# A change to a kernel

A Trainium2 kernel in raw Bass. Each change is traced through the code before it is run; then its result is given, and at the end why.

## The inputs

From the reference program:

~~~python
kernel_name = 'mk_decoder_postln_d2_seqx_r8_881eb0'
~~~

The reference program's inputs, by name, type and shape:

~~~text
x: float32 [4, 512, 128]
ctx_1024: float32 [4, 77, 128]
L0_attn_w_q: float32 [16, 128, 64]
L0_attn_w_k: float32 [16, 128, 64]
L0_attn_w_v: float32 [16, 128, 64]
L0_attn_w_o: float32 [1024, 128]
L0_xattn_wq: float32 [128, 128]
L0_xattn_bq: float32 [128]
L0_xattn_wk: float32 [128, 128]
L0_xattn_bk: float32 [128]
L0_xattn_wv: float32 [128, 128]
L0_xattn_bv: float32 [128]
L0_xattn_wo: float32 [128, 128]
L0_xattn_bo: float32 [128]
L0_ffn_auxfree_bias: float32 [8]
L0_ffn_router_w: float32 [8, 128]
L0_ffn_w1: float32 [8, 128, 128]
L0_ffn_w2: float32 [8, 128, 128]
L1_attn_W_q: float32 [128, 128]
L1_attn_b_q: float32 [128]
L1_attn_W_k: float32 [128, 128]
L1_attn_b_k: float32 [128]
L1_attn_W_v: float32 [128, 128]
L1_attn_b_v: float32 [128]
L1_attn_W_o: float32 [128, 128]
L1_attn_b_o: float32 [128]
L1_xattn_Wq: float32 [128, 1024]
L1_xattn_Wkv: float32 [128, 2048]
L1_xattn_Wo: float32 [1024, 128]
L1_xattn_ln1_w: float32 [128]
L1_xattn_ln1_b: float32 [128]
L1_xattn_ln2_w: float32 [128]
L1_xattn_ln2_b: float32 [128]
L1_ffn_up: float32 [8, 256, 128]
L1_ffn_gate: float32 [8, 256, 128]
L1_ffn_down: float32 [8, 128, 256]
L1_ffn_router: float32 [8, 128]
L1_ffn_w_up_s: float32 [256, 128]
L1_ffn_w_gate_s: float32 [256, 128]
L1_ffn_w_down_s: float32 [128, 256]
~~~

## The kernel

This version passes the check below. Parts that the changes do not touch are left out, as marked.

~~~python
from contextlib import ExitStack
import concourse.bass as bass
from concourse import mybir
F32 = mybir.dt.float32
F32R = mybir.dt.float32r
U32 = mybir.dt.uint32
ALU = mybir.AluOpType
ACT = mybir.ActivationFunctionType
AX = mybir.AxisListType.X
P = 128
BATCH = 4
T = 512
TT = T // P
CTX = 77
HEADS = 16
DH = 64
INNER = HEADS * DH
NC = INNER // P
DB = P // HEADS
EXP = 8
HID = 256
KEYS = T + CTX
KPAD = 592
KPIECE = KPAD // 2
TILES = HEADS * TT
CPAD = CTX + 1
EPS = 1e-5
TH = T // HEADS
QK_IN = 16 * 4 * 5
def build(nc, a):
    with ExitStack() as ctx:
        def sb(name, shape, dt=F32):
            return ctx.enter_context(nc.sbuf_tensor(name, shape, dt))
        def sem(name):
            return ctx.enter_context(nc.semaphore(name))
        signals = []
        def sig(name):
            signals.append(sem(name))
            return signals[-1]
        def sigs(tag, names):
            return {n: sig(f"{n}_{tag}") for n in names.split()}
        ps = ctx.enter_context(nc.psum_tensor("ps", [P, 8, 512], F32))
        pair = [ps[:, 2 * i:2 * i + 2, :].rearrange("p b c -> p (b c)") for i in range(3)]
        OB, YB = ps[:, 6, :], ps[:, 7, :]
        ident, tok_eye, spread = sb("ident", [P, P]), sb("tok_eye", [P, TH]), sb("spread", [P, 4, P])
        head_mask, expert_no = sb("head_mask", [P, HEADS]), sb("expert_no", [P, EXP])
        neg_half = sb("neg_half", [P, TT])
        G = {n: (sb(f"g{n}_h", [P, HEADS, P], F32R), sb(f"g{n}_l", [P, HEADS, P], F32R)) for n in "AE"}
        split_w = {n: (sb(n + "_h", [P, w], F32R), sb(n + "_l", [P, w], F32R)) for n, w in
                   (("wvA", INNER), ("wvE", INNER), ("wqB", P), ("w1C", EXP * P), ("rC", EXP), ("wD", 3 * P), ("rF", EXP))}
        plain_w = {n: sb(n, s) for n, s in
                   (("woA", [P, NC, P]), ("woE", [P, NC, P]), ("wkB", [P, P]), ("wvB", [P, P]), ("woB", [P, P]),
                    ("w2C", [P, EXP, P]), ("woD", [P, P]), ("gateF", [P, EXP + 1, HID]), ("upF", [P, EXP + 1, HID]),
                    ("downF", [P, EXP + 1, 2, P]))}
        bqB, bkB, bD, lnE = sb("bqB", [P, 1]), sb("bkB", [P, 1]), sb("bD", [P, 3]), sb("lnE", [P, 4])
        rows_w = {n: sb(n, [P, w]) for n, w in (("bvB", P), ("boB", P), ("boD", P), ("biasC", EXP))}
        x_in, c_in, cz, cT = sb("x_in", [P, TT, P]), sb("c_in", [P, P]), sb("cz", [P, P]), sb("cT", [P, CTX])
        x0, x1, res = sb("x0", [P, TT, P]), sb("x1", [P, TT, P]), sb("res", [P, TT, P])
# ... lines 59 to 61 left out
        negm, sums, rec, diag = (sb(n, [P, TILES]) for n in ("negm", "sums", "rec", "diag"))
# ... lines 63 to 66 left out
        AW, RW = 13056, 8192
        arena, arena_r = sb("arena", [P, AW]), sb("arena_r", [P, RW], F32R)
        def parts(base, *widths):
            at, out = 0, []
            for w in widths:
                out.append(base[:, at:at + w])
                at += w
            assert at <= base.shape[1], at
            return out
        raw = parts(arena, *[h.shape[1] for h, _ in split_w.values()], *[HEADS * P] * 4)
        raw_qk = [r.rearrange("p (h d) -> p h d", h=HEADS) for r in raw[len(split_w):]]
        V, *rest = parts(arena, 5 * INNER, *[T] * (NC - 1), *[KEYS] * 3, *[5 * P] * 4)
        V = V.rearrange("p (k n) -> p k n", k=5)
        ZT = rest[0:NC - 1] + [res[:].rearrange("p t d -> p (t d)")]
        pr, ptf = rest[NC - 1:NC + 2] + [key32[:, 0:KEYS]], rest[NC + 2:]
        pt = [v.rearrange("p (k q) -> p k q", k=5) for v in ptf]
        xT_in = arena[:, 5 * INNER:5 * INNER + T]
        ys = parts(arena_r, *[T] * 8)
        y_h, y_l = ys[0:4], ys[4:8]
        kb_h, kb_l, qb_h, qb_l = parts(arena_r, HEADS * CPAD, HEADS * CPAD, T, T)
        kb = [v.rearrange("p (h j) -> p h j", h=HEADS) for v in (kb_h, kb_l)]
        q32, pb0, pb1, pbt0, pbt1, k32, khB, klB, v_b, aoB, aoT = parts(
            arena, T, HEADS * CTX, HEADS * CTX, HEADS * P, HEADS * P, CTX, CTX, CTX, P, T, T)
        pb = [v.rearrange("p (h j) -> p h j", h=HEADS) for v in (pb0, pb1)]
        pbt = [v.rearrange("p (h q) -> p h q", h=HEADS) for v in (pbt0, pbt1)]
        h0, h1, silu0, silu1 = parts(arena, 2 * T, 2 * T, T, T)
        ht = [v.rearrange("p (c t) -> p c t", c=2) for v in (h0, h1)]
        silu = [silu0, silu1]
        QW = HEADS * P
        qk_parts = parts(arena_r, QW, QW, QW, QW)
        qs = [v.rearrange("p (c t) -> p c t", c=HEADS) for v in qk_parts[0:2]]
        ks = [v.rearrange("p (e c t) -> p e c t", e=4, c=HEADS) for v in qk_parts[2:4]]
        ex0, ex1, dg, qd, kd, vT, ovT, rr, *qk_hl = parts(arena, 4 * 640, 4 * 640, 4 * P, T, T, T, T, 4 * T, T, T, T, T)
        ex, dg, rr = [ex0, ex1], dg.rearrange("p (i q) -> p i q", i=4), rr.rearrange("p (i t) -> p i t", i=4)
        qk_scratch = nc.dram_tensor("qk_scratch", [4, P, T], F32, kind="Internal").ap()
        w_in, w_hi, w_lo = sem("weights_in"), sem("weights_hi"), sem("weights_lo")
        g_mm, g_hi, g_lo, const_ok = sem("g_product"), sem("g_hi"), sem("g_lo"), sem("constants_set")
        loaded, stored = sig("batch_loaded"), sig("out_stored")
        vstep = sig("vector_step")
        var_ok, rstd_ok, xn_ok = sig("variance_ready"), sig("rstd_ready"), sig("x_ready")
        xt_mm, xh_ok, xl_ok = sig("xT_product"), sig("xT_hi"), sig("xT_lo")
        key_ok = sig("keys_scaled")
        att = {n: sigs(n, "v_mm v_act v_dve y_mm y_hi y_lo score negmax prob norm tr pt pv z proj")
               for n in "AE"}
        B_ = sigs("B", "qkv q kb v score sub prob tr pt_act pt_dve pv ao aot_mm aot proj")
        C_ = sigs("C", "route gin gexp up act down acc")
        D_ = sigs("D", "zero qkv split scratch qk0 qk1 qk2 qk3 score negmax prob mask dsum r spread ov proj")
        F_ = sigs("F", "route up silu h down acc")
        loads = [(ident[:], a["ident"]), (tok_eye[:], a["tok_eye"]), (spread[:], a["spread"]),
                 (head_mask[:], a["head_mask"]), (expert_no[:], a["expert_no"])]
        loads += [(raw_qk[i][0:DH], a[n]) for i, n in enumerate(("wqA", "wkA", "wqE", "wkE"))]
        loads += [(raw[i], a[n]) for i, n in enumerate(split_w)]
        loads += [(t[:], a[n]) for n, t in plain_w.items()]
        loads += [(bqB[:], a["bqB"]), (bkB[:], a["bkB"]), (bD[:], a["bD"]), (lnE[:], a["lnE"])]
        loads += [(t[:], a[n].partition_broadcast(P)) for n, t in rows_w.items()]
        W_ALL = 16 * len(loads)
        def head_and_rows(i):
            return 2 * (i // (2 * TT)) + i % 2, i % (2 * TT) // 2
# ... lines 125 to 127 left out
        def _(sp):
            for dst, src in loads:
                sp.dma_start(dst, src).then_inc(w_in, 16)
        @block.gpsimd
        def _(pool):
            nc.gpsimd.memset(neg_half[:], -0.5).then_inc(const_ok, 1)
        @block.tensor
        def _(pe):
            pe.wait_ge(w_in, W_ALL)
            for i, n in enumerate("AE"):
                for h in range(HEADS):
                    pe.matmul(ps[:, 4 * i + h // 4, P * (h % 4):P * (h % 4) + P], raw_qk[2 * i][0:DH, h], raw_qk[2 * i + 1][0:DH, h],
                              start=True, stop=True).then_inc(g_mm, 1)
        @block.scalar
        def _(act):
            act.wait_ge(w_in, W_ALL)
            for (h, _), r in zip(split_w.values(), raw):
                nc.scalar.copy(h[:], r).then_inc(w_hi, 1)
            for i, n in enumerate("AE"):
                act.wait_ge(g_mm, HEADS * (i + 1))
                nc.scalar.mul(G[n][0][:].rearrange("p (b h) d -> p b (h d)", b=4), ps[:, 4 * i:4 * i + 4, :], DH ** -0.5
                              ).then_inc(g_hi, 1)
# ... lines 150 to 170 left out
        def _(sp):
            one = bass.ds(b, 1)
            sp.dma_start(xT_in, a["xT"][one].rearrange("o p t -> (o p) t")).then_inc(loaded, 16)
            sp.dma_start(x_in[:], a["x"][one].rearrange("o p t d -> (o p) t d")).then_inc(loaded, 16)
            sp.dma_start(c_in[0:CTX], a["ctx"][one].rearrange("o p d -> (o p) d")).then_inc(loaded, 16)
            sp.dma_start(cT[:], a["cT"][one].rearrange("o p t -> (o p) t")).then_inc(loaded, 16)
            sp.wait_ge(D_["split"], 1)
            for i in range(4):
# ... lines 179 to 181 left out
            for u in range(4):
                if u >= 2:
                    sp.wait_ge(D_["score"], 4 * (u - 1))
                for row, (iq, ik) in enumerate(((0, 2), (1, 2), (0, 3), (1, 3))):
                    at = slice(DB * row, DB * row + DB)
                    src = qk_scratch[iq, :, u * P:(u + 1) * P].rearrange("(c x) t -> x c t", x=DB)
                    sp.dma_start(qs[u % 2][at].bitcast(F32), src).then_inc(D_[f"qk{u}"], 16)
                    for e in range(4):
                        src = qk_scratch[ik, :, u * P + TH * e:u * P + TH * e + TH].rearrange("(c x) t -> x c t", x=DB)
                        sp.dma_start(ks[u % 2][at, e].bitcast(F32), src).then_inc(D_[f"qk{u}"], 16)
            sp.wait_ge(xn_ok, 8)
            sp.dma_start(a["out"][one].rearrange("o p t d -> (o p) t d"), x1[:]).then_inc(stored, 16)
            sp.wait_ge(stored, 16)
        @block.gpsimd
        def _(pool):
            def inverse_root(b, k, rows=P, n=TT):
                pool.wait_ge(var_ok, k + 1)
                nc.gpsimd.tensor_tensor(rstd[0:rows, 0:n], veps[0:rows, 0:n], neg_half[0:rows, 0:n], ALU.pow).then_inc(rstd_ok, 1)
            inverse_root(b, 0)
            inverse_root(b, 1)
            pool.wait_ge(xn_ok, 2)
            nc.gpsimd.memset(arena_r[:].bitcast(F32), 0.0).then_inc(D_["zero"], 1)
            inverse_root(b, 2)
            for e in range(HEADS):
                pool.wait_ge(D_["prob"], 4 * e + 4)
                if e >= 1:
                    pool.wait_ge(D_["dsum"], e)
                v = ex[e % 2].rearrange("p (i k) -> p i k", k=640)[:, :, 0:P]
                nc.gpsimd.tensor_tensor(dg, v, ident[:, None, :].to_broadcast([P, 4, P]), ALU.mult).then_inc(D_["mask"], 1)
            inverse_root(b, 3)
            inverse_root(b, 4)
# ... lines 213 to 216 left out
        def _(pe):
            def mm(out, lhsT, rhs, start=True, stop=True):
                return pe.matmul(out, lhsT, rhs, start=start, stop=stop, skip_group_check=True)
            def mm3(out, lhsT, rhs):
                (lh, ll), (rh, rl) = lhsT, rhs
                mm(out, lh, rh, stop=False)
                mm(out, lh, rl, start=False, stop=False)
                return mm(out, ll, rh, start=False)
            def cols(pieces, at):
                return [p[:, at] for p in pieces]
            XT = (xh, xl)
            tok = [slice(P * t, P * t + P) for t in range(TT)]
            def transpose_x(b, k, src, j):
                pe.wait_ge(xn_ok, k + 1)
                for t in range(TT):
                    ins = pe.transpose(YB[:, tok[t]], src[:, t], ident[:])
                ins.then_inc(xt_mm, 1)
            def attention(b, s, n, wv, nk, wo, kx):
# ... lines 235 to 244 left out
                def mix_head(h):
                    if h >= 1:
                        pe.wait_ge(s["y_lo"], h)
                    mm3(YB, [g[:, h, :] for g in G[n]], XT).then_inc(s["y_mm"], 1)
# ... lines 249 to 252 left out
                for i in range(TILES + 6):
# ... lines 254 to 270 left out
                    if i >= 6:
# ... lines 272 to 282 left out
                        if i % 2 == 1:
                            ins.then_inc(s["pv"], 1)
                    if 3 <= i < TILES + 3:
                        j = i - 3
                        pe.wait_ge(s["norm"], j + 1)
                        if nk == TT:
                            bank = ps[:, 4 + j % 2, :]
                            if j >= 2:
                                pe.wait_ge(s["pt"], j - 1)
                        else:
                            bank = pair[2]
                            if j >= 1:
                                pe.wait_ge(s["pt"], j)
                        for k in range(nk):
                            ins = pe.transpose(bank[0:rows[k], P * k:P * k + P], pr[j % 4][:, key[k]], ident[:])
                        ins.then_inc(s["tr"], 1)
                pe.wait_ge(s["z"], NC)
                for q in range(TT):
                    for c in range(NC):
                        ins = mm(YB[:, tok[q]], ZT[c][:, tok[q]], plain_w[wo][:, c, :],
                                 start=c == 0, stop=c == NC - 1)
                ins.then_inc(s["proj"], 1)
            def project(b, s, ready, srcT, w, out):
                pe.wait_ge(ready, 1)
                for t in range(TT):
                    ins = mm(out[:, tok[t]], srcT[:, tok[t]], w[:])
                ins.then_inc(s["proj"], 1)
            def small_heads(b):
                s = B_
                pe.wait_ge(xl_ok, 2)
                mm3(ps[:, 0, :], cols(split_w["wqB"], slice(0, P)), XT).then_inc(s["qkv"], 1)
                mm(ps[:, 1, 0:CTX], plain_w["wkB"][:], cT[:]).then_inc(s["qkv"], 1)
                mm(ps[0:CTX, 2, 0:P], cT[:], plain_w["wvB"][:]).then_inc(s["qkv"], 1)
                pe.wait_ge(s["q"], 1)
                pe.wait_ge(s["kb"], 1)
                pe.wait_ge(s["v"], 1)
                for i in range(TT + 1):
                    if i < TT:
                        if i >= 1:
                            pe.wait_ge(s["sub"], i)
                        for g in range(4):
                            at = slice(4 * CPAD * g, 4 * CPAD * (g + 1))
                            ins = mm3(ps[:, g, 0:4 * CPAD], (qb_h[:, tok[i]], qb_l[:, tok[i]]), (kb_h[:, at], kb_l[:, at]))
                        ins.then_inc(s["score"], 1)
                    if i >= 1:
                        q = i - 1
                        pe.wait_ge(s["prob"], q + 1)
                        for g in range(4):
                            n = 4 * q + g
                            if n >= 2:
                                pe.wait_ge(s["pt_act"] if n % 2 == 0 else s["pt_dve"], (n - 2) // 2 + 1)
                            for h in range(4 * g, 4 * g + 4):
                                ins = pe.transpose(ps[0:CTX, 4 + g % 2, P * (h % 4):P * (h % 4) + P], pb[q % 2][:, h, :],
                                                   ident[:])
                            ins.then_inc(s["tr"], 1)
                        pe.wait_ge(s["pt_act"], 2 * q + 2)
                        pe.wait_ge(s["pt_dve"], 2 * q + 2)
                        if q >= 1:
                            pe.wait_ge(s["ao"], q)
                        for h in range(HEADS):
                            ins = mm(OB[:, DB * h:DB * h + DB], pbt[q % 2][0:CTX, h, :], v_b[0:CTX, DB * h:DB * h + DB])
                        ins.then_inc(s["pv"], 1)
                pe.wait_ge(s["ao"], TT)
                for t in range(TT):
                    ins = pe.transpose(YB[:, tok[t]], aoB[:, tok[t]], ident[:])
                ins.then_inc(s["aot_mm"], 1)
                project(b, s, s["aot"], aoT, plain_w["woB"], OB)
            def route(b, s, w, kx):
                pe.wait_ge(xl_ok, kx)
                for t in range(TT):
                    ins = mm3(YB[:, EXP * t:EXP * t + EXP], (xh[:, tok[t]], xl[:, tok[t]]), cols(split_w[w], slice(0, EXP)))
                ins.then_inc(s["route"], 1)
            def gelu_experts(b):
                s = C_
                route(b, s, "rC", 3)
                for e in range(EXP + 1):
                    if e < EXP:
                        if e >= 2:
                            pe.wait_ge(s["act"], e - 1)
                        mm3(ps[:, e % 2, :], cols(split_w["w1C"], slice(P * e, P * e + P)), XT).then_inc(s["up"], 1)
                    if e >= 1:
                        d = e - 1
                        pe.wait_ge(s["act"], e)
                        if d >= 2:
                            pe.wait_ge(s["acc"], d - 1)
                        for t in range(TT):
                            ins = mm(ps[:, 2 + d % 2, tok[t]], ht[d % 2][:, 0, tok[t]], plain_w["w2C"][:, d, :])
                        ins.then_inc(s["down"], 1)
            def diagonal_attention(b):
                s = D_
                pe.wait_ge(xl_ok, 4)
                for i in range(3):
                    mm3(ps[:, i, :], cols(split_w["wD"], slice(P * i, P * i + P)), XT).then_inc(s["qkv"], 1)
                for e in range(HEADS):
                    u = e // 4
                    if e % 4 == 0:
                        pe.wait_ge(s[f"qk{u}"], QK_IN)
                    if e >= 2:
                        pe.wait_ge(s["prob"], 4 * (e - 1))
                    for i in range(4):
                        ins = mm(ps[:, 4 * (e % 2) + i, :], ks[u % 2][:, e % 4, 4 * i:4 * i + 4, :].rearrange("p c t -> p (c t)"),
                                 qs[u % 2][:, :, TH * (e % 4):TH * (e % 4) + TH])
                    ins.then_inc(s["score"], 1)
                pe.wait_ge(s["r"], 1)
                for i in range(4):
# ... lines 388 to 390 left out
            def swiglu_experts(b):
                s = F_
                route(b, s, "rF", 6)
                for j in range(2 * EXP + 4):
                    if j < 2 * EXP + 2:
# ... lines 396 to 398 left out
                        mm(ps[:, 2 * (j % 2), :], plain_w["gateF"][:, e, P * c:P * c + P], key32[:, 0:T])
                        mm(ps[:, 2 * (j % 2) + 1, :], plain_w["upF"][:, e, P * c:P * c + P], key32[:, 0:T]).then_inc(s["up"], 1)
                    if j >= 3 and j % 2 == 1:
                        d = (j - 3) // 2
                        pe.wait_ge(s["h"], 2 * d + 2)
                        if d >= 2:
                            pe.wait_ge(s["acc"], d - 1)
                        for t in range(TT):
                            for c in range(2):
                                ins = mm(ps[:, 4 + d % 2, tok[t]], ht[d % 2][:, c, tok[t]], plain_w["downF"][:, d, c, :],
                                         start=c == 0, stop=c == 1)
                        ins.then_inc(s["down"], 1)
            attention(b, att["A"], "A", "wvA", TT, "woA", 1)
            transpose_x(b, 0, x0, 0)
            small_heads(b)
            transpose_x(b, 1, x1, 1)
            gelu_experts(b)
            transpose_x(b, 2, x0, 2)
            diagonal_attention(b)
            transpose_x(b, 4, x0, 3)
            pe.wait_ge(xn_ok, 6)
            pe.transpose(OB[:, 0:CTX], cz[0:CTX, :], ident[0:CTX, 0:CTX]).then_inc(xt_mm, 1)
            attention(b, att["E"], "E", "wvE", TT + 1, "woE", 5)
            transpose_x(b, 6, x0, 5)
            swiglu_experts(b)
        @block.scalar
        def _(act):
            def x_hi(b, j, src=None):
                if src is None:
                    act.wait_ge(xt_mm, j)
                    nc.scalar.copy(xh, YB).then_inc(xh_ok, 1)
                else:
                    nc.scalar.copy(keyh[:, 0:src.shape[1]], src).then_inc(xh_ok, 1)
            def attention(b, s, nk):
                rows = [P] * TT + [CTX]
                width = T if nk == TT else KEYS
                at = 0 if nk == TT else 512 - KPIECE
                for g in range(0, 2 * nk, 2):
                    k = g // 2
                    act.wait_ge(s["v_mm"], g + 1)
                    nc.scalar.copy(V[0:rows[k], k, 0:512], ps[0:rows[k], g % 4, :]).then_inc(s["v_act"], 1)
                def mix_hi(h):
                    act.wait_ge(s["y_mm"], h + 1)
                    nc.scalar.copy(y_h[h % 4], YB).then_inc(s["y_hi"], 1)
                mix_hi(0)
                mix_hi(1)
                for i in range(TILES + 3):
                    if i < TILES:
                        act.wait_ge(s["negmax"], i + 1)
                        if i >= 4:
                            act.wait_ge(s["tr"], i - 3)
                        nc.scalar.activation(pr[i % 4][:, 0:width], pair[i % 2][:, at:at + width], ACT.Exp,
                                             bias=negm[:, i:i + 1], accum_out=sums[:, i:i + 1]).then_inc(s["prob"], 1)
                    j = i - 3
                    if j >= 0:
                        act.wait_ge(s["tr"], j + 1)
                        if j >= 4:
                            act.wait_ge(s["pv"], (j - 4) // 2 + 1)
                        src = ps[:, 4 + j % 2, :] if nk == TT else pair[2][:, 0:P * nk]
                        nc.scalar.copy(ptf[j % 4][:, 0:P * nk], src).then_inc(s["pt"], 1)
                    h = i // (2 * TT) * 2 + 2
                    if i % (2 * TT) in (0, 3) and h < HEADS:
                        mix_hi(h if i % (2 * TT) == 0 else h + 1)
            act.wait_ge(loaded, 64)
            x_hi(b, 0, xT_in)
            attention(b, att["A"], TT)
            x_hi(b, 1)
            s = B_
            for q in range(TT):
                act.wait_ge(s["sub"], q + 1)
                nc.scalar.activation(pb[q % 2], pb[q % 2], ACT.Exp).then_inc(s["prob"], 1)
                for g in (0, 2):
                    act.wait_ge(s["tr"], 4 * q + g + 1)
                    nc.scalar.copy(pbt[q % 2][0:CTX, 4 * g:4 * g + 4, :].rearrange("p h q -> p (h q)"),
                                                  ps[0:CTX, 4, :]).then_inc(s["pt_act"], 1)
            act.wait_ge(s["aot_mm"], 1)
            nc.scalar.copy(aoT, YB).then_inc(s["aot"], 1)
            x_hi(b, 2)
            s = C_
            act.wait_ge(s["gin"], 1)
            nc.scalar.activation(gl[:], gl[:], ACT.Exp).then_inc(s["gexp"], 1)
            for e in range(EXP):
                act.wait_ge(s["up"], e + 1)
                if e >= 2:
                    act.wait_ge(s["down"], e - 1)
                nc.scalar.activation(ht[e % 2][:, 0, :], ps[:, e % 2, :], ACT.Gelu).then_inc(s["act"], 1)
            x_hi(b, 3)
            s = D_
            for e in range(HEADS):
                act.wait_ge(s["negmax"], e + 1)
                if e >= 2:
                    act.wait_ge(s["mask"], e - 1)
                for i in range(4):
                    c = 4 * e + i
                    nc.scalar.activation(ex[e % 2][:, T * i:T * i + T], ps[:, 4 * (e % 2) + i, :], ACT.Exp,
                                                      bias=negm[:, c:c + 1], accum_out=sums[:, c:c + 1]).then_inc(s["prob"], 1)
            act.wait_ge(key_ok, 1)
            x_hi(b, 4, key32[:])
            attention(b, att["E"], TT + 1)
            x_hi(b, 6)
            s = F_
            for j in range(2 * EXP + 2):
                act.wait_ge(s["up"], j + 1)
                if j >= 2:
                    act.wait_ge(s["h"], j - 1)
                nc.scalar.activation(silu[j % 2], ps[:, 2 * (j % 2), :], ACT.Silu).then_inc(s["silu"], 1)
        @block.vector
        def _(dve):
            v = nc.vector
            steps = [0]
            def link(ins):
                steps[0] += 1
                ins.then_inc(vstep, 1)
                dve.wait_ge(vstep, steps[0])
            def over(t, shape, axis):
                at = [slice(None)] * t.ndim
                at.insert(axis, None)
                return t[tuple(at)].to_broadcast(shape)
            def norm(b, k, src, dst, rows=P, n=TT):
                for t in range(n):
                    ins = v.bn_stats(stats[0:rows, t, :], src[0:rows, t, :])
                link(ins)
                for t in range(n):
                    ins = v.bn_aggr(mv[0:rows, t, :], stats[0:rows, t, :])
                link(ins)
                v.tensor_scalar(veps[0:rows, 0:n], mv[0:rows, 0:n, 1], EPS, None, ALU.add).then_inc(var_ok, 1)
                dve.wait_ge(rstd_ok, k + 1)
                for t in range(n):
                    ins = v.tensor_scalar(dst[0:rows, t, :], src[0:rows, t, :], mv[0:rows, t, 0:1], rstd[0:rows, t:t + 1],
                                          ALU.subtract, ALU.mult)
                return ins.then_inc(xn_ok, 1)
            def x_lo(b, j, src=None, width=T, keep=False):
                dve.wait_ge(xh_ok, j)
                if keep:
                    v.tensor_copy(key32[:, 0:T], YB)
                v.tensor_tensor(keyl[:, 0:width], YB if src is None else src, keyh[:, 0:width].bitcast(F32),
                                         ALU.subtract).then_inc(xl_ok, 1)
            def attention(b, s, nk):
                rows = [P] * TT + [CTX]
                width = T if nk == TT else KEYS
                at = 0 if nk == TT else 512 - KPIECE
                for g in range(1, 2 * nk, 2):
                    k = g // 2
                    dve.wait_ge(s["v_mm"], g + 1)
                    v.tensor_copy(V[0:rows[k], k, 512:1024], ps[0:rows[k], g % 4, :]).then_inc(s["v_dve"], 1)
                def mix_lo(h):
                    dve.wait_ge(s["y_hi"], h + 1)
                    v.tensor_tensor(y_l[h % 4], YB, y_h[h % 4].bitcast(F32), ALU.subtract).then_inc(s["y_lo"], 1)
                mix_lo(0)
                mix_lo(1)
                for i in range(TILES + 6):
                    if i < TILES:
                        dve.wait_ge(s["score"], i + 1)
                        v.tensor_reduce(negm[:, i:i + 1], pair[i % 2][:, at:at + width], AX, ALU.max,
                                        negate=True).then_inc(s["negmax"], 1)
                    if i >= 2 * TT + 5 and i % (2 * TT) == 5:
                        c = i // (2 * TT) - 1
                        dve.wait_ge(s["pv"], TT * (c + 1))
                        v.tensor_copy(ZT[c], OB).then_inc(s["z"], 1)
                    if 1 <= i <= TILES:
                        j = i - 1
                        dve.wait_ge(s["prob"], j + 1)
                        link(v.reciprocal(rec[:, j:j + 1], sums[:, j:j + 1]))
                        v.tensor_scalar(pr[j % 4][:, 0:width], pr[j % 4][:, 0:width], rec[:, j:j + 1], None, ALU.mult
                                        ).then_inc(s["norm"], 1)
                        h = i // (2 * TT) * 2 + 2
                        if i % (2 * TT) in (1, 4) and h < HEADS:
                            mix_lo(h if i % (2 * TT) == 1 else h + 1)
                dve.wait_ge(s["proj"], 1)
            tiles = lambda t: t.rearrange("p (t d) -> p t d", t=TT)
            def small_heads(b):
                s = B_
                dve.wait_ge(s["qkv"], 1)
                link(v.tensor_scalar(q32, ps[:, 0, :], bqB[:, 0:1], DB ** -0.5, ALU.add, ALU.mult))
                link(v.tensor_copy(qb_h, q32))
                v.tensor_tensor(qb_l, q32, qb_h.bitcast(F32), ALU.subtract).then_inc(s["q"], 1)
                dve.wait_ge(s["qkv"], 2)
                for x in kb:
                    v.memset(x.bitcast(F32)[:, :, CTX:CPAD], 0.0)
                link(v.tensor_scalar(k32, ps[:, 1, 0:CTX], bkB[:, 0:1], None, ALU.add))
                link(v.tensor_copy(khB.bitcast(F32R), k32))
                link(v.tensor_tensor(klB.bitcast(F32R), k32, khB, ALU.subtract))
                for x, src in zip(kb, (khB, klB)):
                    ins = v.tensor_tensor(x[:, :, 0:CTX], over(src, [P, HEADS, CTX], 1),
                                          over(head_mask[:], [P, HEADS, CTX], 2), ALU.mult)
                ins.then_inc(s["kb"], 1)
                dve.wait_ge(s["qkv"], 3)
                v.tensor_tensor(v_b[0:CTX], ps[0:CTX, 2, 0:P], rows_w["bvB"][0:CTX], ALU.add).then_inc(s["v"], 1)
                S = ps[:, 0:4, 0:4 * CPAD].rearrange("p b (h j) -> p b h j", h=4)[:, :, :, 0:CTX]
                for i in range(TT + 1):
                    if i < TT:
                        m = negm[:, HEADS * i:HEADS * i + HEADS].rearrange("p (b h) -> p b h", b=4)
                        dve.wait_ge(s["score"], i + 1)
                        link(v.tensor_reduce(m, S, AX, ALU.max))
                        v.tensor_tensor(pb[i % 2].rearrange("p (b h) j -> p b h j", b=4), S,
                                                    over(m, [P, 4, 4, CTX], 3), ALU.subtract).then_inc(s["sub"], 1)
                    if i >= 1:
                        q = i - 1
                        c = slice(HEADS * q, HEADS * q + HEADS)
                        dve.wait_ge(s["prob"], q + 1)
                        link(v.tensor_reduce(sums[:, c], pb[q % 2], AX, ALU.add))
                        link(v.reciprocal(rec[:, c], sums[:, c]))
                        for g in (1, 3):
                            dve.wait_ge(s["tr"], 4 * q + g + 1)
                            v.tensor_copy(pbt[q % 2][0:CTX, 4 * g:4 * g + 4, :].rearrange("p h q -> p (h q)"),
                                                         ps[0:CTX, 5, :]).then_inc(s["pt_dve"], 1)
                        dve.wait_ge(s["pv"], q + 1)
                        v.tensor_tensor(aoB[:, P * q:P * q + P].rearrange("p (h d) -> p h d", h=HEADS),
                                                   OB[:, 0:P].rearrange("p (h d) -> p h d", h=HEADS),
                                                   over(rec[:, c], [P, HEADS, DB], 2), ALU.mult).then_inc(s["ao"], 1)
                dve.wait_ge(s["proj"], 1)
            def pick(b, scores):
                for t in range(TT):
                    ins = v.max(top[:, t, :], scores[:, t, :])
                link(ins)
                for t in range(TT):
                    ins = v.max_index(idx[:, t, :], top[:, t, :], scores[:, t, :])
                link(ins)
                link(v.tensor_copy(idxf[:], idx[:]))
            def one_hot(dst, n):
                return v.tensor_tensor(dst[:], over(expert_no[:], [P, TT, EXP], 1),
                                       idxf[:, :, n:n + 1].to_broadcast([P, TT, EXP]), ALU.is_equal)
# ... lines 621 to 633 left out
            def gelu_experts(b):
                s = C_
                dve.wait_ge(s["route"], 1)
                logits = YB[:, 0:TT * EXP].rearrange("p (t e) -> p t e", t=TT)
                v.tensor_copy(lg[:], logits)
                link(v.tensor_tensor(biased[:], logits, over(rows_w["biasC"][:], [P, TT, EXP], 1), ALU.add))
                pick(b, biased)
                one_hot(oh1, 0)
                link(one_hot(oh2, 1))
                for n, oh in enumerate((oh1, oh2)):
                    link(v.tensor_tensor(tmp[:], lg[:], oh[:], ALU.mult))
                    link(v.tensor_reduce(gl[:, :, n:n + 1], tmp[:], AX, ALU.add))
                link(v.tensor_reduce(gm[:], gl[:], AX, ALU.max))
                v.tensor_tensor(gl[:], gl[:], over(gm[:], [P, TT, 2], 2), ALU.subtract).then_inc(s["gin"], 1)
                dve.wait_ge(s["gexp"], 1)
                link(v.tensor_reduce(gs[:], gl[:], AX, ALU.add))
                link(v.reciprocal(gr[:], gs[:]))
                link(v.tensor_tensor(gl[:], gl[:], over(gr[:], [P, TT, 2], 2), ALU.mult))
                v.tensor_tensor(comb[:], oh1[:], gl[:, :, 0:1].to_broadcast([P, TT, EXP]), ALU.mult)
                link(v.tensor_tensor(tmp[:], oh2[:], gl[:, :, 1:2].to_broadcast([P, TT, EXP]), ALU.mult))
                link(v.tensor_tensor(comb[:], comb[:], tmp[:], ALU.add))
                for e in range(EXP):
                    accumulate(b, s, e, x1, 2 + e % 2)
                dve.wait_ge(s["acc"], EXP)
            def diagonal_attention(b):
# ... lines 659 to 667 left out
                for e in range(HEADS + 1):
# ... lines 669 to 672 left out
                    if e >= 1:
                        dve.wait_ge(s["mask"], e)
                        v.tensor_reduce(diag[:, 4 * e - 4:4 * e], dg, AX, ALU.add).then_inc(s["dsum"], 1)
                link(v.reciprocal(rec[:], sums[:]))
                link(v.tensor_tensor(diag[:], diag[:], rec[:], ALU.mult))
# ... lines 678 to 683 left out
                dve.wait_ge(s["spread"], 1)
                v.tensor_tensor(ovT, ps[:, 0, :], vT, ALU.mult).then_inc(s["ov"], 1)
                dve.wait_ge(s["proj"], 1)
            def swiglu_experts(b):
                s = F_
# ... lines 689 to 692 left out
                for j in range(2 * EXP + 2):
                    e, c = divmod(j, 2)
                    dve.wait_ge(s["silu"], j + 1)
                    if e >= 2 and c == 0:
                        dve.wait_ge(s["down"], e - 1)
                    v.tensor_tensor(ht[e % 2][:, c, :], ps[:, 2 * (j % 2) + 1, :], silu[j % 2], ALU.mult).then_inc(s["h"], 1)
                    if c == 1 and e >= 1:
                        accumulate(b, s, e - 1, x0, 4 + (e - 1) % 2)
                accumulate(b, s, EXP, x0, 4 + EXP % 2, weighted=False)
                dve.wait_ge(s["acc"], EXP + 1)
            dve.wait_ge(loaded, 64)
            x_lo(b, 1, xT_in)
            attention(b, att["A"], TT)
            link(v.tensor_tensor(res[:], x_in[:], tiles(YB), ALU.add))
            link(v.tensor_tensor(res[:], res[:], x_in[:], ALU.add))
            norm(b, 0, res, x0)
            x_lo(b, 2)
            small_heads(b)
            link(v.tensor_tensor(res[:], tiles(OB), over(rows_w["boB"][:], [P, TT, P], 1), ALU.add))
            link(v.tensor_tensor(res[:], res[:], x0[:], ALU.add))
            norm(b, 1, res, x1)
            x_lo(b, 3)
            gelu_experts(b)
            norm(b, 2, res, x0)
            x_lo(b, 4)
            diagonal_attention(b)
            link(v.tensor_tensor(res[:], tiles(ps[:, 1, :]), over(rows_w["boD"][:], [P, TT, P], 1), ALU.add))
            link(v.tensor_tensor(res[:], res[:], x0[:], ALU.add))
            norm(b, 3, res, x1)
            dve.wait_ge(xn_ok, 4)
            norm(b, 4, x1, x0)
            dve.wait_ge(xn_ok, 5)
            norm(b, 5, c_in[:].rearrange("p (o d) -> p o d", o=1), cz[:].rearrange("p (o d) -> p o d", o=1), CTX, 1)
            dve.wait_ge(xt_mm, 4)
            v.tensor_scalar(key32[:, 0:T], YB, lnE[:, 2:3], lnE[:, 3:4], ALU.mult, ALU.add)
            dve.wait_ge(xt_mm, 5)
            v.tensor_scalar(key32[:, T:KEYS], OB[:, 0:CTX], lnE[:, 0:1], lnE[:, 1:2], ALU.mult, ALU.add).then_inc(key_ok, 1)
            x_lo(b, 5, key32[:], KPAD)
            attention(b, att["E"], TT + 1)
# ... lines 732 to 741 left out
def kernel(**inputs):
# ... lines 743 to 748 left out
    def by_head(w):
        return w.transpose(2, 1, 0)
    def out_proj(w):
        return w.reshape(NC, P, P).transpose(1, 0, 2)
# ... lines 753 to 757 left out
    arrays = {
# ... lines 759 to 763 left out
        "expert_no": np.tile(np.arange(EXP, dtype=f32), (P, 1)),
# ... lines 765 to 783 left out
    aps = {k: nc.dram_tensor(k + "_dram", v.shape, mybir.dt.from_np(v.dtype), kind="ExternalInput").ap()
           for k, v in arrays.items()}
    aps["out"] = nc.dram_tensor("out_dram", (BATCH, P, TT, P), F32, kind="ExternalOutput").ap()
# ... lines 787 to 791 left out
~~~

## The check

Each version is built for the chip and then run in the instruction-level simulator with its race detector on. The run must end, and the outputs must be finite and agree with the reference within bounds. A version can fail by a data race, a semaphore race, a deadlock, NaN or inf, wrong values, a read of memory that it has not written, or a refusal by the build. The simulator fills memory that was never written with NaN and refuses most reads of bytes that still belong to an earlier tile.

## Change 1, to the kernel above

~~~diff
--- before.py
+++ after.py
@@ -83,12 +83,15 @@
         xT_in = arena[:, 5 * INNER:5 * INNER + T]
         ys = parts(arena_r, *[T] * 8)
         y_h, y_l = ys[0:4], ys[4:8]
-        kb_h, kb_l, qb_h, qb_l = parts(arena_r, HEADS * CPAD, HEADS * CPAD, T, T)
+        _, kb_h, kb_l = parts(arena_r, 8 * T, HEADS * CPAD, HEADS * CPAD)
+        qb_h, qb_l = ys[0:2]
         kb = [v.rearrange("p (h j) -> p h j", h=HEADS) for v in (kb_h, kb_l)]
-        q32, pb0, pb1, pbt0, pbt1, k32, khB, klB, v_b, aoB, aoT = parts(
-            arena, T, HEADS * CTX, HEADS * CTX, HEADS * P, HEADS * P, CTX, CTX, CTX, P, T, T)
-        pb = [v.rearrange("p (h j) -> p h j", h=HEADS) for v in (pb0, pb1)]
-        pbt = [v.rearrange("p (h q) -> p h q", h=HEADS) for v in (pbt0, pbt1)]
+        k32, khB, klB = parts(x0[:].rearrange("p t d -> p (t d)"), CTX, CTX, CTX)
+        v_b = x1[0:CTX].rearrange("p t d -> p (t d)")[:, 0:HEADS * (DB + 1)].rearrange("p (h d) -> p h d", h=HEADS)
+        q32, aoB, aoT, xb, *pb = parts(arena, *[T] * 4, *[8 * CTX] * 4, *[8 * P] * 2)
+        pb, pbtf = pb[0:4], pb[4:6]
+        pb = [v.rearrange("p (h j) -> p h j", h=8) for v in pb]
+        pbt = [v.rearrange("p (h q) -> p h q", h=8) for v in pbtf]
         h0, h1, silu0, silu1 = parts(arena, 2 * T, 2 * T, T, T)
         ht = [v.rearrange("p (c t) -> p c t", c=2) for v in (h0, h1)]
         silu = [silu0, silu1]
@@ -108,7 +111,7 @@
         key_ok = sig("keys_scaled")
         att = {n: sigs(n, "v_mm v_act v_dve y_mm y_hi y_lo score negmax prob norm tr pt pv z proj")
                for n in "AE"}
-        B_ = sigs("B", "qkv q kb v score sub prob tr pt_act pt_dve pv ao aot_mm aot proj")
+        B_ = sigs("B", "kv ksplit kb v q_mm q score sub prob tr pt pv ao aot_mm aot resid proj")
         C_ = sigs("C", "route gin gexp up act down acc")
         D_ = sigs("D", "zero qkv split scratch qk0 qk1 qk2 qk3 score negmax prob mask dsum r spread ov proj")
         F_ = sigs("F", "route up silu h down acc")
@@ -197,7 +200,15 @@
             def inverse_root(b, k, rows=P, n=TT):
                 pool.wait_ge(var_ok, k + 1)
                 nc.gpsimd.tensor_tensor(rstd[0:rows, 0:n], veps[0:rows, 0:n], neg_half[0:rows, 0:n], ALU.pow).then_inc(rstd_ok, 1)
+            pool.wait_ge(B_["ksplit"], 1)
+            for x, src in zip(kb, (khB, klB)):
+                ins = nc.gpsimd.tensor_tensor(x[:, :, 0:CTX], src[:, None, :].to_broadcast([P, HEADS, CTX]),
+                                              head_mask[:][:, :, None].to_broadcast([P, HEADS, CTX]), ALU.mult)
+            ins.then_inc(B_["kb"], 1)
             inverse_root(b, 0)
+            pool.wait_ge(xn_ok, 1)
+            nc.gpsimd.tensor_tensor(xb.rearrange("p (t d) -> p t d", t=TT), x0[:], rows_w["boB"][:][:, None, :].to_broadcast([P, TT, P]),
+                                    ALU.add).then_inc(B_["resid"], 1)
             inverse_root(b, 1)
             pool.wait_ge(xn_ok, 2)
             nc.gpsimd.memset(arena_r[:].bitcast(F32), 0.0).then_inc(D_["zero"], 1)
@@ -307,44 +318,48 @@
                 for t in range(TT):
                     ins = mm(out[:, tok[t]], srcT[:, tok[t]], w[:])
                 ins.then_inc(s["proj"], 1)
+            def small_heads_kv(b):
+                pe.wait_ge(loaded, 64)
+                mm(ps[:, 4, 0:CTX], plain_w["wkB"][:], cT[:])
+                mm(ps[0:CTX, 5, 0:P], cT[:], plain_w["wvB"][:]).then_inc(B_["kv"], 1)
             def small_heads(b):
                 s = B_
                 pe.wait_ge(xl_ok, 2)
-                mm3(ps[:, 0, :], cols(split_w["wqB"], slice(0, P)), XT).then_inc(s["qkv"], 1)
-                mm(ps[:, 1, 0:CTX], plain_w["wkB"][:], cT[:]).then_inc(s["qkv"], 1)
-                mm(ps[0:CTX, 2, 0:P], cT[:], plain_w["wvB"][:]).then_inc(s["qkv"], 1)
-                pe.wait_ge(s["q"], 1)
+                mm3(ps[:, 7, :], cols(split_w["wqB"], slice(0, P)), XT).then_inc(s["q_mm"], 1)
                 pe.wait_ge(s["kb"], 1)
                 pe.wait_ge(s["v"], 1)
-                for i in range(TT + 1):
-                    if i < TT:
-                        if i >= 1:
-                            pe.wait_ge(s["sub"], i)
-                        for g in range(4):
+                pe.wait_ge(s["q"], 1)
+                for n in range(2 * TT + 3):
+                    if n < 2 * TT:
+                        i, half = divmod(n, 2)
+                        if n >= 2:
+                            pe.wait_ge(s["sub"], n - 1)
+                        for g in (2 * half, 2 * half + 1):
                             at = slice(4 * CPAD * g, 4 * CPAD * (g + 1))
                             ins = mm3(ps[:, g, 0:4 * CPAD], (qb_h[:, tok[i]], qb_l[:, tok[i]]), (kb_h[:, at], kb_l[:, at]))
                         ins.then_inc(s["score"], 1)
-                    if i >= 1:
-                        q = i - 1
-                        pe.wait_ge(s["prob"], q + 1)
-                        for g in range(4):
-                            n = 4 * q + g
-                            if n >= 2:
-                                pe.wait_ge(s["pt_act"] if n % 2 == 0 else s["pt_dve"], (n - 2) // 2 + 1)
-                            for h in range(4 * g, 4 * g + 4):
-                                ins = pe.transpose(ps[0:CTX, 4 + g % 2, P * (h % 4):P * (h % 4) + P], pb[q % 2][:, h, :],
-                                                   ident[:])
+                    m = n - 2
+                    if 0 <= m < 2 * TT:
+                        pe.wait_ge(s["prob"], m + 1)
+                        for g in range(2):
+                            if m >= 1:
+                                pe.wait_ge(s["pt"], 2 * m + g - 1)
+                            for h in range(4):
+                                ins = pe.transpose(ps[0:CTX, 4 + g, P * h:P * h + P], pb[m % 4][:, 4 * g + h, :], ident[:])
                             ins.then_inc(s["tr"], 1)
-                        pe.wait_ge(s["pt_act"], 2 * q + 2)
-                        pe.wait_ge(s["pt_dve"], 2 * q + 2)
-                        if q >= 1:
-                            pe.wait_ge(s["ao"], q)
-                        for h in range(HEADS):
-                            ins = mm(OB[:, DB * h:DB * h + DB], pbt[q % 2][0:CTX, h, :], v_b[0:CTX, DB * h:DB * h + DB])
+                    m = n - 3
+                    if m >= 0:
+                        q, half = divmod(m, 2)
+                        pe.wait_ge(s["pt"], 2 * m + 2)
+                        if half == 0 and q >= 2:
+                            pe.wait_ge(s["ao"], q - 1)
+                        for h in range(8):
+                            at = (DB + 1) * (8 * half + h)
+                            ins = mm(ps[:, 6 + q % 2, at:at + DB + 1], pbt[m % 2][0:CTX, h, :], v_b[:, 8 * half + h, :])
                         ins.then_inc(s["pv"], 1)
-                pe.wait_ge(s["ao"], TT)
                 for t in range(TT):
-                    ins = pe.transpose(YB[:, tok[t]], aoB[:, tok[t]], ident[:])
+                    pe.wait_ge(s["ao"], t + 1)
+                    ins = pe.transpose(ps[:, 0, tok[t]], aoB[:, tok[t]], ident[:])
                 ins.then_inc(s["aot_mm"], 1)
                 project(b, s, s["aot"], aoT, plain_w["woB"], OB)
             def route(b, s, w, kx):
@@ -408,6 +423,7 @@
                                 ins = mm(ps[:, 4 + d % 2, tok[t]], ht[d % 2][:, c, tok[t]], plain_w["downF"][:, d, c, :],
                                          start=c == 0, stop=c == 1)
                         ins.then_inc(s["down"], 1)
+            small_heads_kv(b)
             attention(b, att["A"], "A", "wvA", TT, "woA", 1)
             transpose_x(b, 0, x0, 0)
             small_heads(b)
@@ -464,15 +480,19 @@
             attention(b, att["A"], TT)
             x_hi(b, 1)
             s = B_
-            for q in range(TT):
-                act.wait_ge(s["sub"], q + 1)
-                nc.scalar.activation(pb[q % 2], pb[q % 2], ACT.Exp).then_inc(s["prob"], 1)
-                for g in (0, 2):
-                    act.wait_ge(s["tr"], 4 * q + g + 1)
-                    nc.scalar.copy(pbt[q % 2][0:CTX, 4 * g:4 * g + 4, :].rearrange("p h q -> p (h q)"),
-                                                  ps[0:CTX, 4, :]).then_inc(s["pt_act"], 1)
+            for n in range(2 * TT + 2):
+                if n < 2 * TT:
+                    act.wait_ge(s["sub"], n + 1)
+                    nc.scalar.activation(pb[n % 4], pb[n % 4], ACT.Exp).then_inc(s["prob"], 1)
+                m = n - 2
+                if m >= 0:
+                    if m >= 2:
+                        act.wait_ge(s["pv"], m - 1)
+                    for g in range(2):
+                        act.wait_ge(s["tr"], 2 * m + g + 1)
+                        nc.scalar.copy(pbtf[m % 2][0:CTX, 4 * P * g:4 * P * g + 4 * P], ps[0:CTX, 4 + g, :]).then_inc(s["pt"], 1)
             act.wait_ge(s["aot_mm"], 1)
-            nc.scalar.copy(aoT, YB).then_inc(s["aot"], 1)
+            nc.scalar.copy(aoT, ps[:, 0, :]).then_inc(s["aot"], 1)
             x_hi(b, 2)
             s = C_
             act.wait_ge(s["gin"], 1)
@@ -566,46 +586,42 @@
                             mix_lo(h if i % (2 * TT) == 1 else h + 1)
                 dve.wait_ge(s["proj"], 1)
             tiles = lambda t: t.rearrange("p (t d) -> p t d", t=TT)
+            def small_heads_kv(b):
+                s = B_
+                dve.wait_ge(s["kv"], 1)
+                for x in kb:
+                    v.memset(x.bitcast(F32)[:, :, CTX:CPAD], 0.0)
+                v.memset(v_b[:, :, DB:DB + 1], 1.0)
+                link(v.tensor_scalar(k32, ps[:, 4, 0:CTX], bkB[:, 0:1], None, ALU.add))
+                link(v.tensor_copy(khB.bitcast(F32R), k32))
+                v.tensor_tensor(klB.bitcast(F32R), k32, khB, ALU.subtract).then_inc(s["ksplit"], 1)
+                v.tensor_tensor(v_b[:, :, 0:DB], ps[0:CTX, 5, 0:P].rearrange("p (h d) -> p h d", h=HEADS),
+                                rows_w["bvB"][0:CTX].rearrange("p (h d) -> p h d", h=HEADS), ALU.add).then_inc(s["v"], 1)
             def small_heads(b):
                 s = B_
-                dve.wait_ge(s["qkv"], 1)
-                link(v.tensor_scalar(q32, ps[:, 0, :], bqB[:, 0:1], DB ** -0.5, ALU.add, ALU.mult))
+                dve.wait_ge(s["q_mm"], 1)
+                link(v.tensor_scalar(q32, YB, bqB[:, 0:1], DB ** -0.5, ALU.add, ALU.mult))
                 link(v.tensor_copy(qb_h, q32))
                 v.tensor_tensor(qb_l, q32, qb_h.bitcast(F32), ALU.subtract).then_inc(s["q"], 1)
-                dve.wait_ge(s["qkv"], 2)
-                for x in kb:
-                    v.memset(x.bitcast(F32)[:, :, CTX:CPAD], 0.0)
-                link(v.tensor_scalar(k32, ps[:, 1, 0:CTX], bkB[:, 0:1], None, ALU.add))
-                link(v.tensor_copy(khB.bitcast(F32R), k32))
-                link(v.tensor_tensor(klB.bitcast(F32R), k32, khB, ALU.subtract))
-                for x, src in zip(kb, (khB, klB)):
-                    ins = v.tensor_tensor(x[:, :, 0:CTX], over(src, [P, HEADS, CTX], 1),
-                                          over(head_mask[:], [P, HEADS, CTX], 2), ALU.mult)
-                ins.then_inc(s["kb"], 1)
-                dve.wait_ge(s["qkv"], 3)
-                v.tensor_tensor(v_b[0:CTX], ps[0:CTX, 2, 0:P], rows_w["bvB"][0:CTX], ALU.add).then_inc(s["v"], 1)
-                S = ps[:, 0:4, 0:4 * CPAD].rearrange("p b (h j) -> p b h j", h=4)[:, :, :, 0:CTX]
-                for i in range(TT + 1):
-                    if i < TT:
-                        m = negm[:, HEADS * i:HEADS * i + HEADS].rearrange("p (b h) -> p b h", b=4)
-                        dve.wait_ge(s["score"], i + 1)
+                for n in range(2 * TT + 4):
+                    if n < 2 * TT:
+                        half = n % 2
+                        S = ps[:, 2 * half:2 * half + 2, 0:4 * CPAD].rearrange("p b (h j) -> p b h j", h=4)[:, :, :, 0:CTX]
+                        m = negm[:, 8 * n:8 * n + 8].rearrange("p (b h) -> p b h", b=2)
+                        dve.wait_ge(s["score"], n + 1)
                         link(v.tensor_reduce(m, S, AX, ALU.max))
-                        v.tensor_tensor(pb[i % 2].rearrange("p (b h) j -> p b h j", b=4), S,
-                                                    over(m, [P, 4, 4, CTX], 3), ALU.subtract).then_inc(s["sub"], 1)
-                    if i >= 1:
-                        q = i - 1
+                        if n >= 4:
+                            dve.wait_ge(s["tr"], 2 * (n - 4) + 2)
+                        v.tensor_tensor(pb[n % 4].rearrange("p (b h) j -> p b h j", b=2), S,
+                                        over(m, [P, 2, 4, CTX], 3), ALU.subtract).then_inc(s["sub"], 1)
+                    if n >= 5 and n % 2 == 1:
+                        q = (n - 5) // 2
                         c = slice(HEADS * q, HEADS * q + HEADS)
-                        dve.wait_ge(s["prob"], q + 1)
-                        link(v.tensor_reduce(sums[:, c], pb[q % 2], AX, ALU.add))
-                        link(v.reciprocal(rec[:, c], sums[:, c]))
-                        for g in (1, 3):
-                            dve.wait_ge(s["tr"], 4 * q + g + 1)
-                            v.tensor_copy(pbt[q % 2][0:CTX, 4 * g:4 * g + 4, :].rearrange("p h q -> p (h q)"),
-                                                         ps[0:CTX, 5, :]).then_inc(s["pt_dve"], 1)
-                        dve.wait_ge(s["pv"], q + 1)
-                        v.tensor_tensor(aoB[:, P * q:P * q + P].rearrange("p (h d) -> p h d", h=HEADS),
-                                                   OB[:, 0:P].rearrange("p (h d) -> p h d", h=HEADS),
-                                                   over(rec[:, c], [P, HEADS, DB], 2), ALU.mult).then_inc(s["ao"], 1)
+                        dve.wait_ge(s["pv"], 2 * q + 2)
+                        o = ps[:, 6 + q % 2, 0:HEADS * (DB + 1)].rearrange("p (h d) -> p h d", h=HEADS)
+                        link(v.reciprocal(rec[:, c], o[:, :, DB]))
+                        v.tensor_tensor(aoB[:, P * q:P * q + P].rearrange("p (h d) -> p h d", h=HEADS), o[:, :, 0:DB],
+                                        over(rec[:, c], [P, HEADS, DB], 2), ALU.mult).then_inc(s["ao"], 1)
                 dve.wait_ge(s["proj"], 1)
             def pick(b, scores):
                 for t in range(TT):
@@ -702,14 +718,14 @@
                 dve.wait_ge(s["acc"], EXP + 1)
             dve.wait_ge(loaded, 64)
             x_lo(b, 1, xT_in)
+            small_heads_kv(b)
             attention(b, att["A"], TT)
-            link(v.tensor_tensor(res[:], x_in[:], tiles(YB), ALU.add))
-            link(v.tensor_tensor(res[:], res[:], x_in[:], ALU.add))
+            link(v.scalar_tensor_tensor(out=res[:], in0=x_in[:], scalar=2.0, in1=tiles(YB), op0=ALU.mult, op1=ALU.add))
             norm(b, 0, res, x0)
             x_lo(b, 2)
             small_heads(b)
-            link(v.tensor_tensor(res[:], tiles(OB), over(rows_w["boB"][:], [P, TT, P], 1), ALU.add))
-            link(v.tensor_tensor(res[:], res[:], x0[:], ALU.add))
+            dve.wait_ge(B_["resid"], 1)
+            link(v.tensor_tensor(res[:], tiles(OB), tiles(xb), ALU.add))
             norm(b, 1, res, x1)
             x_lo(b, 3)
             gelu_experts(b)
~~~

### Trace

1. Diff, in order.
- Layout: `kb_h, kb_l` move to `arena_r` columns 4096 on, and `qb_h, qb_l = ys[0:2]`. `k32, khB, klB` move into `x0`, and `v_b` moves into `x1[0:CTX]` as [77,16,9]. `q32, aoB, aoT, xb`, four `pb` and two `pbtf` are re-laid in `arena`.
- Semaphores: B_ has a new name list.
- GpSimd: builds `kb` after `ksplit`, and builds `xb` after `xn_ok` 1 (`resid`).
- TensorE: `small_heads_kv` goes first (banks 4, 5). `small_heads` runs in half-tiles: scores in banks 0-3, transposes in 4/5, products in 6/7, final transpose in bank 0.
- ScalarE: Exp on halves, and both `pt` copies.
- VectorE: `small_heads_kv`, the half-tile loop, the denominator from column `DB`, `scalar_tensor_tensor` for `res`, and `xb` added to `OB`.

2. Layout in numbers. `arena_r`: 4096 + 2*1248 = 6592, within 8192. `x0`: 3*77 = 231 of 512. `v_b`: 16*9 = 144 of 512. `arena`: q32 0-512, aoB 512-1024, aoT 1024-1536, xb 1536-2048, pb 2048-4512 (4*616), pbtf 4512-6560. The starred name receives six pieces, split 4 and 2. No two B-phase buffers overlap.

3. Do the early `kb` bytes survive attention A? The printed attention uses of `arena_r` are `y_h` and `y_l`, columns 0-4096. The GpSimd memset of all `arena_r` waits for `xn_ok` 2, which norm 1 raises after `proj`, so it follows every score matmul. `qb` reuses ys[0:2]; VectorE writes it after attention A's `proj`, when the y matmuls are finished. Both regions hold.

4. Operands of the early products. `pe.wait_ge(loaded, 64)` is the full count of four loads, so `cT` has landed. The bank 4 matmul has no increment, but the bank 5 one carries `kv`, and the Trainium skill (TensorE page) states that matmuls complete in program order. VectorE reads banks 4 and 5 after `kv` 1. Who could overwrite them too soon? Attention A's transposes into banks 4/5 wait for `norm` 1, which VectorE raises only after its own `small_heads_kv`. ScalarE's early copies use banks `g % 4`. The V and score matmul lines of PE attention are left out; their readers name banks 0-3 only.

5. K split. `k32` is linked, `khB` is linked, and `klB` raises `ksplit`. GpSimd then reads both. The zero column `[:, :, CTX:CPAD]` is written by VectorE ahead of `ksplit`, and PE also waits `v`, a still later VectorE instruction, so every `kb` byte has a producer ordered before the score. The GpSimd operands are all SBUF. `head_mask` was loaded in setup, before the VectorE work behind `ksplit`.

6. Is `x0` overwritten while GpSimd still reads `khB`? Norm 0 writes `x0` after `rstd_ok` 1, raised by the GpSimd instruction after both `kb` products. Each Q7 core takes its share of instruction N before N+1, and an instruction completes when all eight are done; the queue is strict FIFO by the Trainium skill's TensorE page. `rstd_ok` 1 therefore covers the reads. `x1` under `v_b` is next written by norm 1, after `proj`, hence after all products. The previous batch's output DMA from `x1` is closed by `sp.wait_ge(stored, 16)` at the batch end; the loop's own lines are left out.

7. `v_b`: columns 0-7 by the add and column 8 by memset 1.0, disjoint. PE waits `v` 1. The 77x9 slice is fully written.

8. Bank 7 for q. PE waits `xl_ok` 2. VectorE's `x_lo` read YB and had waited `xh_ok`, so ScalarE's read is done too. VectorE reads YB after `q_mm` and PE waits `q` before going on. The pv write to bank 7 at q=1 comes after that.

9. Scores. n=0 banks 0,1; n=1 banks 2,3; n=2 waits `sub` 1, the last read of banks 0,1; n=7 waits `sub` 6, which is unit 5, banks 2,3. `negm` slices end at 64. `pb[n % 4]`: n=4 waits `tr` 2, unit 0's two transposes; n=7 waits `tr` 8, unit 3. Exact.

10. Transposes. Unit m, group g needs `pt` of (m-1, g), count 2(m-1)+g+1 = 2m+g-1, the written value. ScalarE copies after `tr` 2m+g+1, from the bank PE is not writing. `pbtf[m % 2]` at m=2 waits `pv` 1, unit 0; at m=7 `pv` 6, unit 5. Correct.

11. Products. PE waits `pt` 2m+2. q=2 (m=4) waits `ao` 1, the read of bank 6 by q=0; q=3 waits `ao` 2. The end column is 9*15+9 = 144. Each matmul starts its own group, so clearing the bank's bits harms nothing: no column accumulates. VectorE reads after `pv` 2q+2, when both halves are present, and PE is then in the other bank.

12. Can the four engines lock? PE n=3: `sub` 2, `prob` 2, `pt` 1 then `pt` 2; ScalarE gives these at its n=2, needing `sub` 3 (score 3 from PE n=2) and `tr` 2. PE n=4: `sub` 3, `prob` 3, `pt` 3 and 4 from ScalarE n=3, needing `sub` 4 (score 4, PE n=3) and `tr` 4. That gives `pv` 2. VectorE n=5 needs score 6 (PE n=5 with `sub` 4), `tr` 4, then `pv` 2: met. PE n=7 needs `ao` 1 from VectorE n=5. PE n=9 needs `ao` 2 from VectorE n=7, which needs score 8 (PE n=7), `tr` 8 (PE n=5), `pv` 4 (PE n=6). VectorE n=11 needs `pv` 8 from PE n=10, the last trip. ScalarE's last trip n=9 makes `pt` 16. No cycle.

13. Tail. The transpose into bank 0 follows `prob` 8, hence `sub` 8, so VectorE's score reads are over. ScalarE copies bank 0 after `aot_mm`. `project` writes OB after `aot`; `ao` 3 closed the last read of bank 6.

14. `xb`: GpSimd writes it after `xn_ok` 1, when V's readers are done by attention's `proj`. VectorE waits `resid` before reading. x0 is next rewritten in norm 2, after that wait. The later `ht[1]` over 1024-2048 follows norm 1. The GpSimd order `kb`, root 0, `xb`, root 1 matches the VectorE order, without a circular wait.

15. Arithmetic. Column 8 sums the exponentials, and `rec` is its inverse, linked before use. The value bias is scaled by weights that sum to one, as before. `2*x_in + YB` equals the two old adds; only one input is in PSUM. Head mapping: bank 2*half+b, head h lands in pb index 4b+h, pbt the same, v_b index 8*half+h. `sums` loses its B writes, but printed later phases write their columns by `accum_out`. The maximum is at least one exponential of 1 per row, so the divisor is not zero.

16. Semaphores: B_ holds 17 names, each with one producing engine. The printed total is near 94, under the 256 on the core, of which some are reserved.

17. Weighing: no fault emerged. The riskiest access is norm 0's write of `x0` over `khB`/`klB` while GpSimd may read them; `dve.wait_ge(rstd_ok, k + 1)` closes it through GpSimd's order. Some doubt stays on the left-out loop and attention lines. The forecast is that the version passes.

Verdict before the run: it passes the check (chance of passing: 85 in 100).

### Result

The version passed the check.

## Why change 1 passed

A near version failed with a data race:

~~~text
PsumBankConflict: PSUM bank conflict (core 0): DVE READ(ps) and the earlier PE WRITE(ps) both use PSUM bank 6, partitions 0-31, and nothing orders them: the earlier instruction is PE instruction #941 and engine DVE is only synchronized with PE instructions through #925.
Prior Instruction I-1571 :  PE Matmult out=[dt.float32@ps_set+3391:[[4096, 128], [1, 9]]] in=[dt.float32@x1_set+63:[[512, 77], [1, 9]], dt.float32@arena_set+5408:[[13056, 77], [1, 128]]] start_tensor_calc=True stop_tensor_calc=True tile_size=(128, 128) tile_position=(0, 0)  update:S[pv_B]++1
[cut]
~~~

From that version to this one:

~~~diff
--- before.py
+++ after.py
@@ -355,10 +355,10 @@
                             pe.wait_ge(s["ao"], q - 1)
                         for h in range(8):
-                            at = 256 * (q % 2) + (DB + 1) * (8 * half + h)
-                            ins = mm(OB[:, at:at + DB + 1], pbt[m % 2][0:CTX, h, :], v_b[:, 8 * half + h, :])
+                            at = (DB + 1) * (8 * half + h)
+                            ins = mm(ps[:, 6 + q % 2, at:at + DB + 1], pbt[m % 2][0:CTX, h, :], v_b[:, 8 * half + h, :])
                         ins.then_inc(s["pv"], 1)
                 for t in range(TT):
                     pe.wait_ge(s["ao"], t + 1)
-                    ins = pe.transpose(YB[:, tok[t]], aoB[:, tok[t]], ident[:])
+                    ins = pe.transpose(ps[:, 0, tok[t]], aoB[:, tok[t]], ident[:])
                 ins.then_inc(s["aot_mm"], 1)
                 project(b, s, s["aot"], aoT, plain_w["woB"], OB)
@@ -493,5 +493,5 @@
                         nc.scalar.copy(pbtf[m % 2][0:CTX, 4 * P * g:4 * P * g + 4 * P], ps[0:CTX, 4 + g, :]).then_inc(s["pt"], 1)
             act.wait_ge(s["aot_mm"], 1)
-            nc.scalar.copy(aoT, YB).then_inc(s["aot"], 1)
+            nc.scalar.copy(aoT, ps[:, 0, :]).then_inc(s["aot"], 1)
             x_hi(b, 2)
             s = C_
@@ -619,5 +619,5 @@
                         c = slice(HEADS * q, HEADS * q + HEADS)
                         dve.wait_ge(s["pv"], 2 * q + 2)
-                        o = OB[:, 256 * (q % 2):256 * (q % 2) + HEADS * (DB + 1)].rearrange("p (h d) -> p h d", h=HEADS)
+                        o = ps[:, 6 + q % 2, 0:HEADS * (DB + 1)].rearrange("p (h d) -> p h d", h=HEADS)
                         link(v.reciprocal(rec[:, c], o[:, :, DB]))
                         v.tensor_tensor(aoB[:, P * q:P * q + P].rearrange("p (h d) -> p h d", h=HEADS), o[:, :, 0:DB],
~~~

The likeliest break was the per-head product and its read. VectorE reads tile q's sums while TensorE already computes tile q+1. The near version put both tiles in `OB`, only shifted by `256 * (q % 2)`. In the message, offset 3391 is 6*512 + 319, and 319 = 256 + 9*7. That is head 7 of the first half of an odd q, in bank 6, updating `pv_B`. The VectorE read is that of tile q=0 or q=2: q=1 has no `ao` wait (`half == 0 and q >= 2`), and q=3 waits only for `ao` 2, which does not cover the read of q=2; the message does not name the tile. Separate columns do not help: the PSUM page's rule is two engines on one bank and quadrant.

Here `ps[:, 6 + q % 2, at:at + DB + 1]` puts q=1 in bank 7 while q=0 is read in bank 6. `pe.wait_ge(s["ao"], q - 1)` makes q=2 wait for `ao` 1 and q=3 for `ao` 2, the last read of the bank each reuses. Since q=3 now ends in bank 7, the final transposes move from `YB` to `ps[:, 0, tok[t]]`. The one at t=0 waits only for `ao` 1, while VectorE may still read bank 7. Bank 0 is free because PE has waited for `prob` 8, which follows `sub` 8. `project` writes bank 6 after `ao` 4, through `aot`.

The trace in hindsight. The forecast was right. Step 11 decided it, by following the two banks and the waits `ao` 1 and `ao` 2; step 13 covered the move to bank 0 and the reuse of `OB`. Step 17 ranked norm 0's write over `khB`/`klB` as the riskiest access; the near version broke at the place step 11 had closed. Steps 3, 4, 6 and 17 leaned partly on left-out attention or batch-loop lines. The simulator pass settles that those lines raise no fault in its check; behaviour on a chip was not run.

To carry over. When a pipelined product is double-buffered in PSUM, check that the half being written and the half being read lie in different banks or quadrants, not merely different columns, and that each reuse waits for the last read. Then check the work after the loop against the bank the last trip still occupies.
